# Interleaving the hidden-activation transposes with the gate/up product in the routed FFN's TensorE step

A Trainium2 kernel in raw Bass, reviewed for correctness before it was run.

## The reference

~~~python
import numpy as np
import jax
import jax.numpy as jnp
def _softmax(x, axis=-1):
    return jax.nn.softmax(x, axis=axis)
def _gelu(x):
    return jax.nn.gelu(x, approximate=True)
def _silu(x):
    return jax.nn.silu(x)
def _sigmoid(x):
    return jax.nn.sigmoid(x)
def _layernorm(x, axis=-1, eps=1e-05):
    m = jnp.mean(x, axis=axis, keepdims=True)
    v = jnp.var(x, axis=axis, keepdims=True)
    return (x - m) / jnp.sqrt(v + eps)
def _scatter_add(tgt, idx, src, axis=0):
    return tgt.at[idx].add(src)
def _segment_sum(src, seg, n):
    return jax.ops.segment_sum(src, seg, n)
kernel_name = 'mk_adaln_ffn_d1_seqx_r4_70ee34'
def setup_inputs(seed: int=0):
    np.random.seed(seed)
    _w = jnp.asarray
    def _rec_inputs():
        import jax
        import jax.numpy as jnp
        _rk = jax.random.key(seed)
        x = -0.000125 + 0.9999 * jax.random.normal(jax.random.fold_in(_rk, 1), (64, 64, 512), jnp.float32)
        _lenS = 64 - jax.random.randint(jax.random.fold_in(_rk, 7), (64,), 0, max(1, 64 // 4) + 1, jnp.int32)
        _lenS2 = 64 - jax.random.randint(jax.random.fold_in(_rk, 8), (64,), 0, max(1, 64 // 4) + 1, jnp.int32)
        itok_B_0_7 = jax.random.randint(jax.random.fold_in(_rk, 11), (64,), 0, 8, jnp.int32)
        fside_8xS_0 = -0.00162727 + 0.0609077 * jax.random.normal(jax.random.fold_in(_rk, 12), (8, 64), jnp.float32)
        return (x, itok_B_0_7, fside_8xS_0)
    x, itok_B_0_7, fside_8xS_0 = _rec_inputs()
    def _L0_cond_setup():
        import jax, jax.numpy as jnp
        import numpy as np
        B, C, T = (64, 64, 512)
        D, N = (64, 8)
        key = jax.random.key(seed)
        k_x, k_s, k_w, k_b = jax.random.split(key, 4)
        scale = 1.0 / np.sqrt(C)
        x = jax.random.normal(k_x, (B, C, T), dtype=jnp.float32)
        subjects = jax.random.randint(k_s, (B,), 0, N, dtype=jnp.int64)
        weights = jax.random.normal(k_w, (N, C, D), dtype=jnp.float32) * scale
        bias = jax.random.normal(k_b, (N, D), dtype=jnp.float32) * scale
        return {'x': x, 'subjects': subjects, 'weights': weights, 'bias': bias}
    _L0_cond_all = _L0_cond_setup()
    _L0_cond_in = {k: v for k, v in _L0_cond_all.items() if k in ('weights',)}
    del _L0_cond_all
    def _L0_ffn_setup():
        import jax, jax.numpy as jnp
        import numpy as np
        NUM_EXPERTS = 16
        TOP_K = 4
        N_GROUP = 4
        TOPK_GROUP = 2
        SCALING = 2.5
        def _route(x, gate_weight, expert_bias):
            logits = x @ gate_weight.T
            scores = jax.nn.sigmoid(logits)
            biased = scores + expert_bias[None, :]
            T = x.shape[0]
            gsz = NUM_EXPERTS // N_GROUP
            grp = biased.reshape(T, N_GROUP, gsz)
            top2, _ = jax.lax.top_k(grp, 2)
            group_scores = top2.sum(-1)
            _, gidx = jax.lax.top_k(group_scores, TOPK_GROUP)
            gmask = jax.nn.one_hot(gidx, N_GROUP, dtype=scores.dtype).sum(1)
            emask = jnp.repeat(gmask, gsz, axis=1)
            masked = jnp.where(emask > 0, biased, -jnp.inf)
            _, sel = jax.lax.top_k(masked, TOP_K)
            w = jnp.take_along_axis(scores, sel, axis=1)
            w = w / (w.sum(-1, keepdims=True) + 1e-20)
            return (w * SCALING, sel)
        def _moe(x, w, sel, gate_proj, up_proj, down_proj):
            cw = (jax.nn.one_hot(sel, NUM_EXPERTS, dtype=x.dtype) * w[..., None]).sum(1)
            def body(acc, inp):
                g, u, d, we = inp
                y = jax.nn.silu(x @ g.T) * (x @ u.T) @ d.T
                return (acc + we[:, None] * y, None)
            out, _ = jax.lax.scan(body, jnp.zeros_like(x), (gate_proj, up_proj, down_proj, cw.T))
            return out
        key = jax.random.key(seed)
        ks = jax.random.split(key, 9)
        B, S, H, I = (2, 256, 512, 256)
        w = lambda k, shape: jax.random.normal(k, shape, jnp.float32) * 0.02
        return {'hidden_states': jax.random.normal(ks[0], (B, S, H), jnp.float32), 'gate_weight': w(ks[1], (NUM_EXPERTS, H)), 'expert_bias': jnp.zeros((NUM_EXPERTS,), jnp.float32), 'gate_proj': w(ks[2], (NUM_EXPERTS, I, H)), 'up_proj': w(ks[3], (NUM_EXPERTS, I, H)), 'down_proj': w(ks[4], (NUM_EXPERTS, H, I)), 'shared_gate': w(ks[5], (I, H)), 'shared_up': w(ks[6], (I, H)), 'shared_down': w(ks[7], (H, I))}
    _L0_ffn_all = _L0_ffn_setup()
    _L0_ffn_in = {k: v for k, v in _L0_ffn_all.items() if k in ('gate_weight', 'expert_bias', 'gate_proj', 'up_proj', 'down_proj', 'shared_gate', 'shared_up', 'shared_down')}
    del _L0_ffn_all
    return {'x': x, 'itok_B_0_7': itok_B_0_7, 'fside_8xS_0': fside_8xS_0, 'L0_cond_weights': _L0_cond_in['weights'], 'L0_ffn_gate_weight': _L0_ffn_in['gate_weight'], 'L0_ffn_expert_bias': _L0_ffn_in['expert_bias'], 'L0_ffn_gate_proj': _L0_ffn_in['gate_proj'], 'L0_ffn_up_proj': _L0_ffn_in['up_proj'], 'L0_ffn_down_proj': _L0_ffn_in['down_proj'], 'L0_ffn_shared_gate': _L0_ffn_in['shared_gate'], 'L0_ffn_shared_up': _L0_ffn_in['shared_up'], 'L0_ffn_shared_down': _L0_ffn_in['shared_down']}
def reference(x, itok_B_0_7, fside_8xS_0, L0_cond_weights, L0_ffn_gate_weight, L0_ffn_expert_bias, L0_ffn_gate_proj, L0_ffn_up_proj, L0_ffn_down_proj, L0_ffn_shared_gate, L0_ffn_shared_up, L0_ffn_shared_down):
    import jax
    import jax.numpy as jnp
    def _L0_cond_ref(x, subjects, weights, bias):
        import jax, jax.numpy as jnp
        import numpy as np
        B, C, T = (64, 64, 512)
        D, N = (64, 8)
        w = weights[subjects]
        b = bias[subjects]
        out = jnp.einsum('bct,bcd->bdt', x, w)
        out = out + b[:, :, None]
        return out
    def _L0_ffn_ref(hidden_states, gate_weight, expert_bias, gate_proj, up_proj, down_proj, shared_gate, shared_up, shared_down):
        import jax, jax.numpy as jnp
        import numpy as np
        NUM_EXPERTS = 16
        TOP_K = 4
        N_GROUP = 4
        TOPK_GROUP = 2
        SCALING = 2.5
        def _route(x, gate_weight, expert_bias):
            logits = x @ gate_weight.T
            scores = jax.nn.sigmoid(logits)
            biased = scores + expert_bias[None, :]
            T = x.shape[0]
            gsz = NUM_EXPERTS // N_GROUP
            grp = biased.reshape(T, N_GROUP, gsz)
            top2, _ = jax.lax.top_k(grp, 2)
            group_scores = top2.sum(-1)
            _, gidx = jax.lax.top_k(group_scores, TOPK_GROUP)
            gmask = jax.nn.one_hot(gidx, N_GROUP, dtype=scores.dtype).sum(1)
            emask = jnp.repeat(gmask, gsz, axis=1)
            masked = jnp.where(emask > 0, biased, -jnp.inf)
            _, sel = jax.lax.top_k(masked, TOP_K)
            w = jnp.take_along_axis(scores, sel, axis=1)
            w = w / (w.sum(-1, keepdims=True) + 1e-20)
            return (w * SCALING, sel)
        def _moe(x, w, sel, gate_proj, up_proj, down_proj):
            cw = (jax.nn.one_hot(sel, NUM_EXPERTS, dtype=x.dtype) * w[..., None]).sum(1)
            def body(acc, inp):
                g, u, d, we = inp
                y = jax.nn.silu(x @ g.T) * (x @ u.T) @ d.T
                return (acc + we[:, None] * y, None)
            out, _ = jax.lax.scan(body, jnp.zeros_like(x), (gate_proj, up_proj, down_proj, cw.T))
            return out
        B, S, H = hidden_states.shape
        x = hidden_states.reshape(-1, H)
        w, sel = _route(x, gate_weight, expert_bias)
        out = _moe(x, w, sel, gate_proj, up_proj, down_proj)
        shared = jax.nn.silu(x @ shared_gate.T) * (x @ shared_up.T) @ shared_down.T
        return (out + shared).reshape(B, S, H)
    x = x + _L0_ffn_ref(_L0_cond_ref(x, itok_B_0_7, L0_cond_weights, fside_8xS_0), L0_ffn_gate_weight, L0_ffn_expert_bias, L0_ffn_gate_proj, L0_ffn_up_proj, L0_ffn_down_proj, L0_ffn_shared_gate, L0_ffn_shared_up, L0_ffn_shared_down)
    return x
_drawn_inputs = setup_inputs
def setup_inputs(seed=0):
    import zlib
    import numpy as np
    out = dict(_drawn_inputs(seed))
    spreads = {'L0_ffn_expert_bias': (0.0, 0.1)}
    factors = {'fside_8xS_0': 6.835}
    for name, (base, spread) in spreads.items():
        noise = np.random.default_rng([zlib.crc32(name.encode()), seed]).standard_normal(out[name].shape)
        drawn = base * np.exp(spread * noise) if base else spread * noise
        out[name] = jnp.asarray(drawn.astype(out[name].dtype))
    for name, factor in factors.items():
        out[name] = (out[name] * factor).astype(out[name].dtype)
    return out
~~~

## The kernel before

This version passed the check below.

Parts that the change does not touch are left out, as marked.

~~~python
from contextlib import ExitStack
import concourse.bass as bass
from concourse import mybir
F32 = mybir.dt.float32
F32R = mybir.dt.float32r
F16 = mybir.dt.float16
I32 = mybir.dt.int32
U32 = mybir.dt.uint32
ALU = mybir.AluOpType
ACT = mybir.ActivationFunctionType
AX = mybir.AxisListType
P = 128
B, C, H = 64, 64, 512
N = B * C
NT = N // P
E, TOPK = 16, 4
NG, GS, TOPG = 4, 4, 2
SCALING = 2.5
I = 256
HK, IK = H // P, I // P
UP = HK * 2 * I
EW = UP + IK * H
BC = 16
NB = NT // BC
LEAD = 8
BE = BC * E
SPLITS = 3
NS = 8
NR = (N * TOPK + E * (P - 1)) // P
NRP = NR + NR % 2
RING = 8
YRING = 8
AHEAD = 14
SHUFFLE_AHEAD = 10
EARLY_AHEAD = 8
H_RING = RING + YRING
H_LATE = 8
QUADS = 4
Q = P // QUADS
DUO_TILES = 2
SPREADS = QUADS + 1
WRING = 2 * RING
SP_PACK = 4
SP_BITS = 6
PAD_SETS = 8
PADS = PAD_SETS * P
PIECES = 3
PW = EW // PIECES
LAST_PIECE = (2 * SPLITS - 1) * PIECES - 1
ENTRIES = 2
PAIRS = ENTRIES * TOPK
DUO = 2
ENTRY_RING = 4
X_CHUNK = 4
BIG = 3.0e38
NRD = NRP // 2
ODD = 2.0 ** -12
ROUND = 1.5 * 2 ** 23
ROUTE_STEPS = {0: ("groups",), 1: ("best_groups",), 2: ("top_experts",), 3: ("first_weights",), 4: ("ties",),
# ... lines 60 to 62 left out
ENTRY_STEPS = {12: (0,), 13: (1,), 14: (2,), 15: (3,), 16: (4, 5), 17: (6, 7), 18: (8, 9), 19: (10, 11),
               20: (12, 13), 21: (14, 15)}
FILL_STEPS = {14: (0,), 15: (1,), 16: (2, 3), 17: (4, 5), 18: (6, 7), 19: (8, 9), 20: (10, 11), 21: (12, 13),
              22: (14, 15)}
N_GROUPS = NT // ENTRIES
PE_POS_FFN = {7: 1}
PE_WORDS = 15
PE_SP_WORDS = 16
SHARED_LOAD = 3
SHARED_HIGH = {6: 0, 7: 1, 8: 2}
SHARED_LOW = {11: 0, 13: 1, 15: 2}
DVE_COPIES = 18
KEPT_IN_X = RING
KEPT = 2 * EW // H
KEPT_ORDER = [k * (KEPT // 2) + 2 * j + i for j in range(PIECES) for k in range(2) for i in range(2)]
HIGHS = {18: (1, 0), 19: (1, 1), 22: (1, 2), 25: (2, 0), 29: (2, 1), NT: (2, 2)}
LOWS = {21: (1, 0), 23: (1, 1), 24: (1, 2), 26: (2, 0), 30: (2, 1), NT: (2, 2)}
GROUP = 4
RAW_LOADS = {15: 1, 16: 2, 23: 3, 31: 4}
WARM_UP = 8
DVE_HEAD = 77
SP_STEPS = 6
N_PAIRS = NT // 2
LATE_CONSTS = range(3, 8)
EIGHT = 8
SUBJECT_BITS = 3
X_PAIRS = RING // 2
LOGIT_TILES = P // Q
LOGIT_GROUPS = NT // LOGIT_TILES
X_COPIES = {1: 1, 5: 2, 9: 3, 13: 4, 17: 5, 21: 6, 25: 7}
FIRST_X_COPY = 15
DVE_HIGHS = 2
FIRST_X_COPIES = {16: (2, 3)}
PADS_CLEAR = 1
WEIGHTS_STORE = 3
FIRST_GATHER = 18
GATHERS = {18: (0, 1), 19: (2, 3, 4, 5), 20: (6, 7), 21: (8, 9), 22: (10, 11), 23: (12, 13)}
class Tile:
    def __init__(self, rnd, slot):
        self.rnd, self.slot = rnd, slot
    def __add__(self, d):
        return Tile(self.rnd + (self.slot + d) // RING, (self.slot + d) % RING)
    def done(self, d=0):
        return self.rnd * RING + (self.slot + d)
def tile_at(n):
# ... lines 108 to 120 left out
def build(nc, x, x_pairs, itok, fside, cond_w, gate_w, expert_bias, ffn_w, out):
    x_rows = x.rearrange("b c t -> (b c) t")
    h_rows = nc.dram_tensor("h_rows", [N + PADS, H + E], F32).ap()
    with ExitStack() as ctx:
        def sb(name, shape, dt=F32):
            return ctx.enter_context(nc.sbuf_tensor(name, shape, dt))
        def ps(name):
            return ctx.enter_context(nc.psum_tensor(name, [P, 512], F32))
        def sem(name):
            return ctx.enter_context(nc.semaphore(name))
# ... lines 131 to 155 left out
        with nc.sbuf_tensor("kept_w", [P, SPLITS * 2 * EW], F32) as kept_w:
# ... lines 157 to 159 left out
        with nc.sbuf_tensor("x_low", [P, RING * H], F32R) as x_low:
# ... lines 161 to 163 left out
        with nc.sbuf_tensor("tok_high", [P, RING * (H + E)], F32R) as tok_high:
# ... lines 165 to 167 left out
        with nc.sbuf_tensor("aT_low", [P, 2 * H], F32R) as aT_low:
# ... lines 169 to 176 left out
        with nc.sbuf_tensor("entry_high", [P, GROUP * H], F32R) as entry_high:
            pass
        entry_flat = sb("entry", [P, GROUP * H * 2], F16)
        with nc.sbuf_tensor("ties_low", [P, 3 * BC * (LEAD + E)], F32R) as ties_low:
# ... lines 181 to 237 left out
        ROWS = 13
# ... lines 239 to 347 left out
        SMALL = 2 * 16
        TURNS = (NR - RING) // (2 * RING) * 2
        FFN = (NT, NR - RING * TURNS - 2, TURNS, 2)
        PE_FFN = (NT, NR - RING * TURNS - 1, TURNS, 1)
        EARLY = (NT, 2 * RING, TURNS - 2, NR - RING * TURNS)
        LAST = NT + NR - 1
# ... lines 354 to 418 left out
        def _(sp):
# ... lines 420 to 446 left out
            def shuffle(t, n, w_slot, tiles):
                if n is None or n >= NT + RING:
                    sp.wait_ge(turned, t.done(tiles - NT - RING))
                    sp.sem_inc(sp_clear, 1)
                for k in range(tiles):
# ... lines 452 to 472 left out
            def routed_step(t, n):
                k = t.slot % SP_PACK
                if k == 0:
                    kept[:] = [sp.value_load(sp_word[0:1, bass.ds(
                        t.rnd * (RING // SP_PACK) + (t.slot // SP_PACK - NT // SP_PACK), 1)])]
                word = (kept[0] >> (SP_BITS * k)) & ((1 << SP_BITS) - 1)
                with sp.If(word):
                    turn = (word >> 1).with_bounds(min_val=0, max_val=E)
# ... lines 481 to 491 left out
                    sp.sem_inc(sp_clear, 1)
                sp.wait_ge(y_ready, t.done(1))
                sp.sem_inc(scatter_ok, 1)
            def step(t, n, j):
# ... lines 496 to 516 left out
        def _(pool):
# ... lines 518 to 522 left out
            pool.wait_ge(blank, 2)
            link(pool.affine_select(out=ident[:], in_=ident[:], compare_op=ALU.not_equal, fill=1.0,
                                    base=0, pattern=[[-1, P]], channel_multiplier=1))
            def iota(out_ap, pattern, base, per_partition):
# ... lines 527 to 556 left out
            for m in range(N_PAIRS):
                if m == 1:
                    pool.wait_ge(subjects_ready, 1)
                if m == 1 or m > 0 and m % 2 == 0:
                    word = pool.value_load(subject_word[0:1, m // 2:m // 2 + 1])
                for n, first, second in ((2 * m, 4 * m, 4 * m + 1), (2 * m + 1, 4 * m + 3, 4 * m + 2)):
# ... lines 563 to 590 left out
            for n in range(NT):
# ... lines 592 to 610 left out
                for r in GATHERS.get(n, ()):
                    if r == RING - GROUP:
                        pool.wait_ge(gu_done, NT - 2 * GROUP)
                    gather(r)
            for s in range(YRING):
# ... lines 616 to 622 left out
        def _(act):
# ... lines 624 to 635 left out
            def split_high(turn, j):
                raw, high, low = first_piece(turn, j)
                act.activation(high, raw, ACT.Copy).then_inc(high_ready, 1)
            def copy_xT(t, n):
                act.wait_ge(turned, t.done(1 - NT))
                act.wait_ge(gu_done, NT - GROUP if n == NT else t.done(-1))
                act.activation(xT_hi[:, t.slot % 2, :], psT[t.slot % 2][:], ACT.Copy).then_inc(xhi_ready, 1)
            def copy_shared_xT(n):
                g, j = divmod(n, GROUP)
# ... lines 645 to 653 left out
                if g >= 2 and j == 0:
                    act.wait_ge(gu_done, GROUP * (g - 1))
                if n == NT - GROUP:
                    act.wait_ge(table_done, N_GROUPS)
# ... lines 658 to 705 left out
            def copy_hidT(t, n):
                act.wait_ge(hid_xposed, t.done(1))
                if n is None or n >= 2:
                    act.wait_ge(down_done, t.done(-1))
                act.activation(hidT_hi[:, t.slot % 2, :], psH[:, 0:I], ACT.Copy).then_inc(hidhi_ready, 1)
            def copy_y(t, n):
                s = t.slot % YRING
                act.wait_ge(down_done, t.done(1))
                if n is None or n >= YRING:
                    act.wait_ge(scattered[s], y_round(t) * 16)
                else:
                    act.wait_ge(h_stored[RING + s], 16 * (NT // H_RING))
                act.activation(y_ring[:, s, :], psY[t.slot % 2][:], ACT.Copy).then_inc(y_ready, 1)
            def shared_silu(g, c):
                act.wait_ge(gu_done, GROUP * g + 2 * c + 1)
                if c == 1 and g > 0:
                    act.wait_ge(down_done, GROUP * g)
                elif c == 0 and g > 1:
                    act.wait_ge(down_done, GROUP * (g - 1))
                elif c == 0 and g == 1:
                    for k in range(2):
                        act.wait_ge(h_stored[k], 16 * (NT // H_RING))
                act.activation(shared_hid(g, c), psGU[0][:], ACT.Silu).then_inc(silu_ready, 2)
            def shared_hid_highs(g, c):
                act.wait_ge(hid_ready, GROUP * g + 2 * c + 2)
# ... lines 731 to 734 left out
            def split_ahead(n):
                turn, j = HIGHS[n]
                if j == 0:
                    act.wait_ge(raw_loaded, 16 * turn)
                act.wait_ge(gu_done, KEPT_IN_X + (turn - 1) * KEPT + (j + 1) * GROUP)
                split_high(turn, j)
            def shared_step(n):
# ... lines 742 to 765 left out
            def next_weights(t, word):
                turn = (word >> 8) & 31
                raw_piece, split_piece = word & 7, (word >> 3) & 31
                def piece(k):
                    raw, high, low = split_slot((raw_piece + k).with_bounds(min_val=0, max_val=2 * PIECES - 1),
                                                (split_piece + k).with_bounds(min_val=0, max_val=LAST_PIECE))
                    act.activation(high, raw, ACT.Copy).then_inc(high_ready, 1)
                with act.If(turn):
                    act.wait_ge(raw_loaded, turn * 16)
# ... lines 775 to 777 left out
                    with act.If(more_pieces):
                        act.wait_ge(down_done, t.done(-1))
                        piece(1)
                        with act.If(more_pieces >> 1):
# ... lines 782 to 785 left out
            def step(t, n, j):
# ... lines 787 to 791 left out
                if n != LAST:
                    word = act.value_load(act_word[0:1, bass.ds(t.done(-NT), 1)])
                else:
                    copy_hidT(t + -1, n - 1)
                act.wait_ge(gu_done, t.done(1))
                act.wait_ge(hid_ready, t.done(-1))
                act.activation(silu[:, t.slot % 2, :], psGU[t.slot % 2][:, 0:I], ACT.Silu
                               ).then_inc(silu_ready, 1)
                if n != NT and n != LAST:
                    copy_hidT(t + -1, None if n is None else n - 1)
                if n is None or n < LAST - 1:
                    copy_xT(t + 2, None if n is None else n + 2)
                if n == NT:
# ... lines 805 to 808 left out
                if n == NT + 2:
                    act.wait_ge(y_ready, NT)
                if n is None or NT + 2 <= n < LAST:
                    copy_y(t + -2, None if n is None else n - 2)
                if n != LAST:
# ... lines 814 to 817 left out
            run_tiles(act, *FFN, step)
            act.wait_ge(down_done, LAST - 1)
            for k in range(IK):
                act.wait_ge(hid_xposed, LAST + 1 + k)
                act.activation(last_hidT(hidT_hi, k), last_hid_bank(k), ACT.Copy).then_inc(hidhi_ready, 1)
            act.wait_ge(y_ready, LAST - 1)
            for n in (LAST - 1, LAST):
                copy_y(tile_at(n), n)
        @block.tensor
        def _(pe):
# ... lines 828 to 831 left out
            def bias():
                pe.wait_ge(subj_ready, 1)
                subj = subj1h[:, :].rearrange("n (c two) -> n two c", two=2)
                for half in range(2):
                    mm = pe.matmul(psH[:, half * NT:(half + 1) * NT], fside2[:], subj[:, half, :],
                                   start=True, stop=True)
                mm.then_inc(bias_ps, 1)
            def transposes(dst, src, parts):
                for k in range(parts):
                    mm = pe.transpose(dst[:, k * P:(k + 1) * P], src[:, k * P:(k + 1) * P], ident[:])
                return mm
            def positions(b):
# ... lines 844 to 854 left out
            def group_logits(g):
# ... lines 856 to 858 left out
                if g > 0:
                    pe.wait_ge(scored, g)
                for k in range(HK):
                    for j in range(LOGIT_TILES):
                        mm = pe.matmul(psLT[j * Q:(j + 1) * Q, :], gate_sb[:, k * Q:(k + 1) * Q],
                                       kept_xT(g * LOGIT_TILES + j)[:, k * P:(k + 1) * P],
                                       start=(k == 0), stop=(k == HK - 1), tile_position=(0, j * Q))
                mm.then_inc(logits_done, 1)
            def turn_logits(g):
                pe.wait_ge(logitsT_ready, g + 1)
                if g > 0:
                    pe.wait_ge(scored, g)
                pe.transpose(psL, logitsT[:], ident[:]).then_inc(logits_turned, 1)
            def cond(m):
                at = m % X_PAIRS * 2
# ... lines 874 to 886 left out
            def turn_h(n):
                pe.wait_ge(h_ready, n + 1)
                if n >= 2:
                    pe.wait_ge(a_xT_ready, n - 1)
                transposes(psT[n % 2], h_row(n), HK).then_inc(a_xposed, 1)
            for m in range(N_PAIRS + 1):
                if m < N_PAIRS:
                    cond(m)
                if m == 0:
                    bias()
                if m >= 1:
                    for n in (2 * m - 2, 2 * m - 1):
                        turn_h(n)
                g, phase = divmod(m - 2, 2)
                if 0 <= g < LOGIT_GROUPS - 1 and phase == 1:
                    if g == 0:
                        pe.wait_ge(small_loaded, SMALL)
                    group_logits(g)
                elif 1 <= g < LOGIT_GROUPS and phase == 0:
                    turn_logits(g - 1)
            positions(0)
            group_logits(LOGIT_GROUPS - 1)
            turn_logits(LOGIT_GROUPS - 1)
            def word_tables():
                pe.wait_ge(tables_ready, 1)
                def sums(at, *terms):
                    for k, (column, rows_e) in enumerate(terms):
                        mm = pe.matmul(psT[0][0:1, at:at + rows_e.shape[1]], column, rows_e[:, :],
                                       start=(k == 0), stop=(k == len(terms) - 1))
                    return mm
                def col(k):
                    return e_cols[:, k:k + 1]
                sums(0, (col(ACT_K), preparing), (place_k[:, 0:1], piece_no), (col(ACT_MORE), prep_ends[:, 0:NR]))
                sums(NR, (part_no[0:E, 0:1], running), (col(DVE_K), preparing), (place_k[:, 1:2], piece_no),
                     (col(DVE_MORE), prep_ends[:, 0:NR]))
                sums(2 * NR, (col(PE_K), running))
                sums(3 * NR, (part_no[0:E, 0:1], takes)).then_inc(words_summed, 1)
            def sp_table():
                pe.matmul(psT[1][0:1, 0:NRP], e_cols[:, USED:USED + 1], first[:], start=True, stop=False)
                pe.matmul(psT[1][0:1, 0:NRP], raw_col[:], prep_ends[:], start=False, stop=True
                          ).then_inc(sp_words_summed, 1)
            def spread_limits():
                pe.wait_ge(limits_ready, 1)
                pe.matmul(psT[1][:, NRP:2 * NRP - 1], limits[:], running[:], start=True, stop=True
                          ).then_inc(limits_spread, 1)
            def xpose_hid(t, n):
                pe.wait_ge(hid_ready, t.done(1))
                if n is None or n >= 1:
                    pe.wait_ge(hidT_ready, t.done())
                transposes(psH, hid[:, t.slot % 2, :], IK).then_inc(hid_xposed, 1)
            def weights(t, n):
                word = pe.value_load(pe_word[0:1, bass.ds(t.done(-NT), 1)])
                at = pe.snap((word >> 6).with_bounds(min_val=0, max_val=SPLITS - 1) * (2 * EW))
                return lambda col: split_w[:, bass.ds(at + col, H)], word & 63
            def split_product(dst, high, low, slot, parts, w, col):
                for k in range(parts):
                    c = slice(k * P, (k + 1) * P)
                    for a, at in ((high, 0), (high, EW), (low, 0)):
                        mm = pe.matmul(dst, a[:, slot, c], w(at + col + k * H), start=(k == 0 and a is high and at == 0),
                                       stop=(k == parts - 1 and a is low))
                return mm
            def gate_up(t, n, w, needed):
                if needed is not None:
                    pe.wait_ge(low_done, needed)
                pe.wait_ge(xT_ready, t.done(1))
                if n == NT:
                    pe.wait_ge(silu_ready, NT)
                else:
                    pe.wait_ge(hid_ready, t.done(-1))
                split_product(psGU[t.slot % 2][:], xT_hi, xT_lo, t.slot % 2, HK, w, 0).then_inc(gu_done, 1)
            def down(t, n, w):
                pe.wait_ge(hidT_ready, t.done(1))
                if n is None or n >= 2:
                    pe.wait_ge(y_ready, t.done(-1))
                split_product(psY[t.slot % 2][:], hidT_hi, hidT_lo, t.slot % 2, IK, w, UP).then_inc(down_done, 1)
            def fill_slots(g):
                pe.wait_ge(entry_ready, g + 1)
                if g == 0:
                    pe.wait_ge(pos_read, NB)
                s = g % ENTRY_RING
                for q in range(PAIRS):
                    d, half = q // DUO, q % DUO
                    mm = pe.matmul(psM[:, 0:NRD], lane1h[:, s, d, :, half], entry[:, s, d, :, half],
                                   start=(g == 0 and q == 0), stop=(g == N_GROUPS - 1 and q == PAIRS - 1),
                                   skip_group_check=True)
                mm.then_inc(table_done, 1)
            def shared_product(g, c, up):
                col = up * I + c * P
                for k in range(HK):
                    high, low = group_high(g)[:, :, k * P:(k + 1) * P], group_low(g, k)
                    in_four = psGU[up][:].rearrange("p (t q) -> p t q", q=P)
                    as_low = in_four if len(low.shape) == 3 else psGU[up][:].rearrange("p (a i q) -> p a i q", a=2, q=P)
                    w = k * H + col
                    pe.matmul(in_four, split_w[:, w:w + P], high, start=(k == 0), stop=False)
                    pe.matmul(as_low, split_w[:, w:w + P], low, start=False, stop=False)
                    mm = pe.matmul(in_four, split_w[:, EW + w:EW + w + P], high, start=False, stop=(k == HK - 1))
                return mm
            def shared_down(g, j):
                n = GROUP * g + j
                if j == 0:
                    pe.wait_ge(hidT_ready, GROUP * (g + 1))
                if n >= 2:
                    pe.wait_ge(y_ready, n - 1)
                token = slice(j * P, (j + 1) * P)
                for c in range(IK):
                    low = shared_hid_low(g, c)
                    for a, at in ((shared_hid_high(g, c), 0), (shared_hid_high(g, c), EW), (low, 0)):
                        w = at + UP + c * H
                        mm = pe.matmul(psY[n % 2][:], a[:, token], split_w[:, w:w + H], start=(c == 0 and a is not low and at == 0),
                                       stop=(c == IK - 1 and a is low))
                mm.then_inc(down_done, 1)
            def shared_step(n):
                g, part = divmod(n, GROUP)
                if part == 0:
                    pe.wait_ge(xT_ready, GROUP * (g + 1))
                    if g > 0:
                        pe.wait_ge(silu_ready, GROUP * g)
                    shared_product(g, 0, 0).then_inc(gu_done, 1)
                elif part == 1:
                    if g > 0:
                        pe.wait_ge(hid_ready, GROUP * g)
                    shared_product(g, 0, 1).then_inc(gu_done, 1)
                    if g > 0:
                        shared_down(g - 1, 0)
                elif part == 2:
                    if g > 0:
                        for j in range(1, GROUP):
                            shared_down(g - 1, j)
                else:
                    pe.wait_ge(silu_ready, GROUP * g + 2)
                    shared_product(g, 1, 0).then_inc(gu_done, 1)
                    if n in PE_POS_FFN:
                        positions(PE_POS_FFN[n])
                    pe.wait_ge(hid_ready, GROUP * g + 2)
                    shared_product(g, 1, 1).then_inc(gu_done, 1)
                if n == PE_WORDS:
                    word_tables()
                elif n == PE_SP_WORDS:
                    sp_table()
                    spread_limits()
                for e in FILL_STEPS.get(n, ()):
                    fill_slots(e)
            pe.wait_ge(h_ready, NT)
            pe.wait_ge(low_done, PIECES)
            for n in range(NT):
                shared_step(n)
            pe.wait_ge(scored, LOGIT_GROUPS)
            pe.sem_inc(hid_xposed, NT)
            pe.wait_ge(words_ready, 1)
            kept = []
            def step(t, n, j):
                if j == 0:
                    kept.clear()
                at, needed = weights(t, n)
                kept.append(at)
                if n == LAST:
                    down(t + -2, n - 2, weights(t + -2, n - 2)[0])
                    xpose_hid(t + -1, n - 1)
                    gate_up(t, n, kept[-1], needed)
                    return
                gate_up(t, n, kept[-1], needed)
                if n == NT:
                    for k in range(GROUP):
                        shared_down(NT // GROUP - 1, k)
                else:
                    xpose_hid(t + -1, None if n is None else n - 1)
                if n is None or n >= NT + 2:
                    down(t + -2, None if n is None else n - 2,
                         kept[-3] if j >= 2 else weights(t + -2, None if n is None else n - 2)[0])
            def xpose_last_hid():
                pe.wait_ge(hid_ready, LAST + 1)
                for k in range(IK):
                    pe.transpose(last_hid_bank(k), hid[:, tile_at(LAST).slot % 2, k * P:(k + 1) * P], ident[:]
                                 ).then_inc(hid_xposed, 1)
            def last_downs(w, last_w):
                slot = tile_at(LAST - 1).slot % 2
                pe.wait_ge(hidT_ready, LAST)
                pe.wait_ge(y_ready, LAST - 2)
                for k in range(IK):
                    for a, at in ((hidT_hi, 0), (hidT_hi, EW), (hidT_lo, 0)):
                        if k == IK - 1 and a is hidT_lo:
                            xpose_last_hid()
                        mm = pe.matmul(psY[slot][:], a[:, slot, k * P:(k + 1) * P], w(at + UP + k * H),
                                       start=(k == 0 and a is hidT_hi and at == 0), stop=(k == IK - 1 and a is hidT_lo))
                mm.then_inc(down_done, 1)
                slot = tile_at(LAST).slot % 2
                pe.wait_ge(y_ready, LAST - 1)
                for k in range(IK):
                    pe.wait_ge(hidhi_ready, LAST + 1 + k)
                    pe.matmul(psY[slot][:], last_hidT(hidT_hi, k), last_w(UP + k * H), start=(k == 0), stop=False)
                    pe.matmul(psY[slot][:], last_hidT(hidT_hi, k), last_w(EW + UP + k * H), start=False, stop=False)
                    pe.wait_ge(hidT_ready, LAST + 1 + k)
                    mm = pe.matmul(psY[slot][:], last_hidT(hidT_lo, k), last_w(UP + k * H), start=False, stop=(k == IK - 1))
                mm.then_inc(down_done, 1)
            run_tiles(pe, *PE_FFN, step)
            last_downs(weights(tile_at(LAST - 1), LAST - 1)[0], kept[-1])
        @block.vector
        def _(v):
            count = [0]
            def put(ins):
                count[0] += 1
                ins.then_inc(dve, 1)
            def settle():
                v.wait_ge(dve, count[0])
            def link(ins):
                put(ins)
                settle()
            def tt(o, a, b, op):
                put(v.tensor_tensor(o, a, b, op))
            def ts(o, a, s1, s2, op0, op1=None):
                if op1 is None:
                    put(v.tensor_scalar(o, a, s1, s2, op0))
                else:
                    put(v.tensor_scalar(o, a, s1, s2, op0, op1))
# ... lines 1101 to 1106 left out
            def over_chunks(ap, chunks):
                return ap.unsqueeze(1).to_broadcast([ap.shape[0], chunks, ap.shape[1]])
            v.memset(ident[:], 0.0).then_inc(blank, 1)
            v.memset(ones[:], 1.0).then_inc(blank, 1)
            v.memset(zeros[:], 0.0).then_inc(blank, 1)
# ... lines 1112 to 1137 left out
            for half in range(2):
                a, b = half * C, half * C + C
                v.tensor_copy(bias_tok[a:b, :], psH[a:b, half * NT:(half + 1) * NT]).then_inc(bias_ready, 1)
            settle()
            def split_low(turn, j):
                raw, high, low = first_piece(turn, j)
                v.wait_ge(high_ready, PIECES * turn + j + 1)
                v.tensor_tensor(low, raw, high.bitcast(F32), ALU.subtract).then_inc(low_done, 1)
            for n in range(DVE_COPIES):
                v.wait_ge(a_xposed, n + 1)
# ... lines 1148 to 1196 left out
            def chosen_experts(b):
                equal = ties[0][:, :, LEAD:]
                for src, dst, d in ((1, 2, 2), (2, 1, 4), (1, 2, 8)):
                    tt(ties[dst][:, :, LEAD:], ties[src][:, :, LEAD:], ties[src][:, :, LEAD - d:-d], ALU.add)
                    settle()
                order_ok = ties[1][:, :, LEAD:]
# ... lines 1203 to 1208 left out
            def count_slots(b):
                counts = [mask[:, b, :, :], *cum_part]
                for src, dst, d in ((0, 1, 1), (1, 2, 2), (2, 1, 4), (1, 2, 8)):
                    tt(counts[dst][:, LEAD:, :], counts[src][:, LEAD:, :], counts[src][:, LEAD - d:-d, :], ALU.add)
                    settle()
                v.tensor_tensor(cum[:, b * BC + 1:(b + 1) * BC + 1, :], counts[2][:, LEAD:, :],
# ... lines 1215 to 1323 left out
            def expert_columns():
                tt(e_prod[:], e_rows[0:E, :, :], ident[0:E, 0:E].unsqueeze(1).to_broadcast([E, ROWS, E]), ALU.mult)
                tt(raw_prod[:], sp_raw[0:E, :], ident[0:E, 0:E], ALU.mult)
                settle()
                put(v.tensor_reduce(e_cols[:], e_prod[:], AX.X, ALU.add))
                put(v.tensor_reduce(raw_col[:], raw_prod[:], AX.X, ALU.add))
                settle()
            def tile_tables():
                tiles = iota_tile[0:E, 0:NR]
                def col(k):
                    return e_cols[:, k:k + 1]
                ts(begun[:], tiles, col(START), col(USED), ALU.is_ge, ALU.mult)
                ts(over[:], tiles, col(END), col(NOT_LAST), ALU.is_ge, ALU.mult)
                ts(first[:], iota_tile[0:E, :], col(START), None, ALU.is_equal)
                ts(from_prep[:], tiles, col(PREP), None, ALU.is_ge)
                ts(prep_ends[:], iota_tile[0:E, :], col(PREP_END), None, ALU.is_equal)
                ts(takes[:], iota_tile[0:E, 0:E + SPLITS + 2], col(TURN), None, ALU.is_equal)
                v.tensor_scalar(limits[:], ones[0:E, :], col(LIMIT), None, ALU.mult).then_inc(limits_ready, 1)
                settle()
                tt(running[:], begun[:], over[:], ALU.subtract)
                stt(preparing[:], tiles, col(PREP_END), from_prep[:], ALU.is_le, ALU.mult)
                settle()
                v.scalar_tensor_tensor(out=piece_no[:], in0=tiles, scalar=col(PREP), in1=preparing[:],
                                       op0=ALU.subtract, op1=ALU.mult).then_inc(tables_ready, 1)
                settle()
# ... lines 1349 to 1392 left out
            def make_entries(g):
                if g == 0:
                    v.wait_ge(consts, 3)
                if g == 0:
                    v.wait_ge(gu_done, KEPT_IN_X)
                if g >= ENTRY_RING:
                    v.wait_ge(table_done, g - ENTRY_RING + 1)
# ... lines 1400 to 1433 left out
            def split_x(t):
                v.wait_ge(xhi_ready, t.done(1))
                v.tensor_tensor(xT_lo[:, t.slot % 2, :], psT[t.slot % 2][:], xT_hi[:, t.slot % 2, :].bitcast(F32),
                                ALU.subtract).then_inc(xT_ready, 1)
            def split_shared_x(n):
# ... lines 1439 to 1447 left out
            def shared_mix(g, c):
                v.wait_ge(silu_ready, GROUP * g + 2 * c + 2)
                v.wait_ge(gu_done, GROUP * g + 2 * c + 2)
                hid_c = shared_hid(g, c)
                v.tensor_tensor(hid_c, hid_c, psGU[1][:], ALU.mult).then_inc(hid_ready, 2)
            def split_shared_hid(g, c):
                v.wait_ge(hidhi_ready, GROUP * g + 2 * c + 2)
                hid_c = shared_hid(g, c)
                v.tensor_tensor(shared_hid_low(g, c), hid_c, shared_hid_high(g, c).bitcast(F32), ALU.subtract
                                ).then_inc(hidT_ready, 2)
            def shared_step(n):
                g, part = divmod(n, GROUP)
# ... lines 1460 to 1488 left out
            def turn_x(t):
                v.wait_ge(xT_ready, t.done(-1))
                v.wait_ge(shuffled[t.slot // DUO_TILES], (t.rnd - (NT // RING - 1)) * 16 * SPREADS)
                v.transpose(psT[t.slot % 2][:].rearrange("p (k b j) -> p k j b", k=HK, j=QUADS),
                            x_duo[:, t.slot // DUO_TILES, :, t.slot % DUO_TILES, :].rearrange(
                                "p j (k a) -> p k j a", k=HK)).then_inc(turned, 1)
            def split_hid(t):
                v.wait_ge(hidhi_ready, t.done(1))
                v.tensor_tensor(hidT_lo[:, t.slot % 2, :], psH[:, 0:I], hidT_hi[:, t.slot % 2, :].bitcast(F32),
                                ALU.subtract).then_inc(hidT_ready, 1)
            def mix(t, n, w_slot, expert):
                v.wait_ge(silu_ready, t.done(1))
                if n is None or n >= 2:
                    v.wait_ge(hid_xposed, t.done(-1))
                half = t.slot % 2
                gate, up = silu[:, half, :], psGU[half][:, I:2 * I]
                v.scalar_tensor_tensor(out=hid[:, half, :], in0=gate, scalar=w_ring[:, w_slot, bass.ds(expert, 1)],
                                       in1=up, op0=ALU.mult, op1=ALU.mult).then_inc(hid_ready, 1)
            def next_weights(word):
                level = (word >> 12) & 63
                raw_piece, split_piece = (word >> 4) & 7, (word >> 7) & 31
                def piece(k):
                    raw, high, low = split_slot((raw_piece + k).with_bounds(min_val=0, max_val=2 * PIECES - 1),
                                                (split_piece + k).with_bounds(min_val=0, max_val=LAST_PIECE))
                    v.wait_ge(high_ready, level + k)
                    v.sem_inc(dve_clear, 1)
                    v.tensor_tensor(low, raw, high.bitcast(F32), ALU.subtract).then_inc(low_done, 1)
                with v.If(level):
                    piece(0)
# ... lines 1518 to 1620 left out
            def copy_y(t):
                s = t.slot % YRING
                v.wait_ge(down_done, t.done(1))
                v.wait_ge(y_ready, t.done())
                v.wait_ge(scattered[s], y_round(t) * 16)
                v.tensor_copy(y_ring[:, s, :], psY[t.slot % 2][:]).then_inc(y_ready, 1)
            first_word = []
            for n in range(NT):
                shared_step(n)
            run_tiles(v, *EARLY, step, DVE_HEAD)
            for k in range(IK):
                v.wait_ge(hidhi_ready, LAST + 1 + k)
                v.tensor_tensor(last_hidT(hidT_lo, k), last_hid_bank(k), last_hidT(hidT_hi, k).bitcast(F32), ALU.subtract
                                ).then_inc(hidT_ready, 1)
def kernel(x, itok_B_0_7, fside_8xS_0, L0_cond_weights, L0_ffn_gate_weight, L0_ffn_expert_bias,
           L0_ffn_gate_proj, L0_ffn_up_proj, L0_ffn_down_proj, L0_ffn_shared_gate, L0_ffn_shared_up,
# ... lines 1637 to 1654 left out
    arrays = {
# ... lines 1656 to 1658 left out
        "fside": np.tile(np.asarray(fside_8xS_0), (1, 2)),
        "cond_w": np.tile(np.asarray(L0_cond_weights).transpose(1, 0, 2).reshape(C, NS * C), (2, 1)),
        "gate_w": np.ascontiguousarray(np.pad(columns(np.asarray(L0_ffn_gate_weight)[None])[0],
                                              ((0, 0), (0, 0), (0, Q - E))).reshape(P, HK * Q)),
        "expert_bias": np.tile(np.asarray(L0_ffn_expert_bias), (P, 1)),
# ... lines 1664 to 1666 left out
    args = [nc.dram_tensor(n, a.shape, mybir.dt.from_np(a.dtype), kind="ExternalInput").ap()
            for n, a in arrays.items()]
    out = nc.dram_tensor("out", [N + PADS, H], F32, kind="ExternalOutput").ap()
# ... lines 1670 to 1673 left out
~~~

## The change

The routed FFN step on TensorE used to run the whole gate/up product of tile t and then both 128-column transposes of tile t-1's hidden activations. This version places the first transpose between the second and third contraction blocks of the gate/up product and leaves the second directly after it. `xpose_hid` is split into `xpose_first`, which carries the waits, and `xpose_second`, which carries the `hid_xposed` increment. `split_product` gains a `between` table of callbacks keyed by contraction block, and the first routed tile and the last tile keep their old order.

~~~diff
--- before.py
+++ after.py
@@ -928,38 +928,44 @@
             def spread_limits():
                 pe.wait_ge(limits_ready, 1)
                 pe.matmul(psT[1][:, NRP:2 * NRP - 1], limits[:], running[:], start=True, stop=True
                           ).then_inc(limits_spread, 1)
-            def xpose_hid(t, n):
+            def xpose_first(t):
                 pe.wait_ge(hid_ready, t.done(1))
-                if n is None or n >= 1:
-                    pe.wait_ge(hidT_ready, t.done())
-                transposes(psH, hid[:, t.slot % 2, :], IK).then_inc(hid_xposed, 1)
+                pe.wait_ge(hidT_ready, t.done())
+                pe.transpose(psH[:, 0:P], hid[:, t.slot % 2, 0:P], ident[:])
+            def xpose_second(t):
+                pe.transpose(psH[:, P:2 * P], hid[:, t.slot % 2, P:2 * P], ident[:]).then_inc(hid_xposed, 1)
+            def xpose_hid(t):
+                xpose_first(t)
+                xpose_second(t)
             def weights(t, n):
                 word = pe.value_load(pe_word[0:1, bass.ds(t.done(-NT), 1)])
                 at = pe.snap((word >> 6).with_bounds(min_val=0, max_val=SPLITS - 1) * (2 * EW))
                 return lambda col: split_w[:, bass.ds(at + col, H)], word & 63
-            def split_product(dst, high, low, slot, parts, w, col):
+            def split_product(dst, high, low, slot, parts, w, col, between):
                 for k in range(parts):
+                    if k in between:
+                        between[k]()
                     c = slice(k * P, (k + 1) * P)
                     for a, at in ((high, 0), (high, EW), (low, 0)):
                         mm = pe.matmul(dst, a[:, slot, c], w(at + col + k * H), start=(k == 0 and a is high and at == 0),
                                        stop=(k == parts - 1 and a is low))
                 return mm
-            def gate_up(t, n, w, needed):
+            def gate_up(t, n, w, needed, between):
                 if needed is not None:
                     pe.wait_ge(low_done, needed)
                 pe.wait_ge(xT_ready, t.done(1))
                 if n == NT:
                     pe.wait_ge(silu_ready, NT)
                 else:
                     pe.wait_ge(hid_ready, t.done(-1))
-                split_product(psGU[t.slot % 2][:], xT_hi, xT_lo, t.slot % 2, HK, w, 0).then_inc(gu_done, 1)
-            def down(t, n, w):
+                split_product(psGU[t.slot % 2][:], xT_hi, xT_lo, t.slot % 2, HK, w, 0, between).then_inc(gu_done, 1)
+            def down(t, n, w, between):
                 pe.wait_ge(hidT_ready, t.done(1))
                 if n is None or n >= 2:
                     pe.wait_ge(y_ready, t.done(-1))
-                split_product(psY[t.slot % 2][:], hidT_hi, hidT_lo, t.slot % 2, IK, w, UP).then_inc(down_done, 1)
+                split_product(psY[t.slot % 2][:], hidT_hi, hidT_lo, t.slot % 2, IK, w, UP, between).then_inc(down_done, 1)
             def fill_slots(g):
                 pe.wait_ge(entry_ready, g + 1)
                 if g == 0:
                     pe.wait_ge(pos_read, NB)
@@ -1039,21 +1045,22 @@
                     kept.clear()
                 at, needed = weights(t, n)
                 kept.append(at)
                 if n == LAST:
-                    down(t + -2, n - 2, weights(t + -2, n - 2)[0])
-                    xpose_hid(t + -1, n - 1)
-                    gate_up(t, n, kept[-1], needed)
+                    down(t + -2, n - 2, weights(t + -2, n - 2)[0], {})
+                    xpose_hid(t + -1)
+                    gate_up(t, n, kept[-1], needed, {})
                     return
-                gate_up(t, n, kept[-1], needed)
                 if n == NT:
+                    gate_up(t, n, kept[-1], needed, {})
                     for k in range(GROUP):
                         shared_down(NT // GROUP - 1, k)
-                else:
-                    xpose_hid(t + -1, None if n is None else n - 1)
+                    return
+                gate_up(t, n, kept[-1], needed, {2: lambda: xpose_first(t + -1)})
+                xpose_second(t + -1)
                 if n is None or n >= NT + 2:
                     down(t + -2, None if n is None else n - 2,
-                         kept[-3] if j >= 2 else weights(t + -2, None if n is None else n - 2)[0])
+                         kept[-3] if j >= 2 else weights(t + -2, None if n is None else n - 2)[0], {})
             def xpose_last_hid():
                 pe.wait_ge(hid_ready, LAST + 1)
                 for k in range(IK):
                     pe.transpose(last_hid_bank(k), hid[:, tile_at(LAST).slot % 2, k * P:(k + 1) * P], ident[:]
~~~

## The check

The check is the build for the chip, then a run in the instruction-level simulator with its race detector on. The run must end, and the outputs must be finite and agree with the reference within bounds. The ways it can end:

A. it passes
B. a data race: two accesses to the same memory (SBUF, PSUM or DRAM) that nothing orders, a PSUM bank conflict among them
C. a semaphore race: a wait that different increments can meet, or an increment or clear that is not ordered with a wait and can change what the wait sees
D. deadlock or hang: instructions wait on each other for ever, whether the build finds the cycle, the simulator stops, or the run times out
E. NaN or inf turns up in an output or on the way
F. wrong values: finite, but they differ from the reference by more than the check allows
G. a read of memory that was never written or still holds another tile's data, or an access out of bounds
H. the build refuses the kernel: no space, an operand or instruction that the hardware rules do not allow, or a check of the builder such as low-precision accumulation
I. the chip stops the program with an error

## The review, before the run

**Deadlock (highest risk).** `gu_done` for tile t now comes after the waits `hid_ready >= t` and `hidT_ready >= t-1` (t as a tile index). These stand for `mix(t-1)` and the low split of tile t-2. Neither may depend on gate_up(t).
- `mix(t-1)` needs `silu_ready` for t-1. ScalarE issues that silu in step t-1 after `act.wait_ge(gu_done, t.done(1))`, which is gate_up(t-1). It also needs `hid_xposed >= t-2`, which PE step t-2 gives.
- `split_hid(t-2)` needs `hidhi_ready >= t-1`. ScalarE's `copy_hidT(t + -1, ...)` in step t-1 gives it, after `hid_xposed >= t-1` from PE step t-1 and `down_done >= t-3` from PE step t-2.
- ScalarE's later work in step t-1 also stays behind PE step t-1. `copy_xT(t+1)` needs `gu_done >= t`, and `copy_y(t-3)` needs down(t-3). The shown `down_done` wait in `next_weights` asks for down(t-3).
- The remaining way to a cycle is VectorE running `mix(t)` before `split_hid(t-2)`. The VectorE step body is not shown, so this place deserves the least trust.
- Such an order would have stalled the old PE step behind silu, mix and split after every gate/up product. At `n == LAST` the old code already runs `xpose_hid` before `gate_up`, so that tile needs the same dependency.

**First routed trip, n = NT+1 = 33.** `xpose_first` waits for `hid_ready >= 33`, which is `mix(NT)`, and it follows silu of gate_up(NT). It also waits for `hidT_ready >= 32`. `split_shared_hid` adds 2 for each of two chunks over eight groups, which makes 32. The last `shared_down` has already waited for that value. `hid_xposed` starts from `pe.sem_inc(hid_xposed, NT)`.

**Step n = NT.** The new `return` skips a second `gate_up`, the transpose and `down`. None of these ran there before: there was one `gate_up` call, `xpose_hid` stood under `else`, and `down` required `n >= NT + 2`.

**Dropped condition.** `if n is None or n >= 1` was true at every call, because `xpose_hid` was called only with None or values of at least NT.

**psH reuse.** The first transpose still follows every gate_up wait and both transpose waits. `hidT_ready` for t-2 implies that VectorE's `split_hid` has read psH. Through `hidhi_ready` it also implies that ScalarE's copy has finished. Moving the write earlier in PE order loses no ordering edge.

**Completion of the first transpose.** It carries no increment of its own. Consumers wait on `hid_xposed`, raised by the second transpose. The Trainium skill's "TensorE: Matmul & The Clock Gate" states that matmuls start and complete in program order, so the later increment covers the earlier write. Other groups here already rely on that, with one increment on the last matmul.

**hid reuse.** `mix(t+1)` overwrites the slot of t-1 only after `hid_xposed >= t`, which now follows `xpose_second`.

**Open accumulation group.** psGU holds a partial sum while the transpose writes psH. The Trainium skill's "PSUM — Partial Sum Buffer" limits a start flag's clear to its own bank and quadrants. Each PSUM tensor here is `[P, 512]` fp32, a full bank, so psGU's bits survive. `last_downs` already transposes inside an open product.

**Counts.** There is still one `gu_done`, one `hid_xposed` and one `down_done` per applicable tile, except that `xpose_last_hid` raises `hid_xposed` on each of its two transposes for tile `LAST`. `HK` is 4, so key 2 fires exactly once. Without it the first half would never be written.

**Indices and closures.** Columns `0:P` and `P:2 * P` match the old loop with `IK` = 2. The lambda runs inside the same call, so `t` is right. All callers of `split_product`, `gate_up` and `down` pass the new argument.

**Builder and numerics.** Operands, dtypes and start/stop flags are unchanged. Register expressions in the mid-product waits add a little pressure beside the snapped weight offsets. The arithmetic order within each bank is unchanged.

Chances: A 89%, B 2%, C 1%, D 5%, E 0.5%, F 0.5%, G 0.5%, H 1%, I 0.5%.

Forecast: A

## The result

The version passed the check. It also gave the right result on a Trainium2 chip.

## Why

The change moves one TensorE write into an open product and makes `gu_done` depend on two more waits. Number the tiles from 0 and look at PE step t.

**No cycle through `gu_done`.** In PE order, `xpose_first(t-1)` now comes before the increment of `gu_done` for tile t. It waits for `hid_ready >= t` and `hidT_ready >= t-1`.
- The holder of the first is `mix(t-1)`. It waits for `silu_ready`, and ScalarE issues that silu after `act.wait_ge(gu_done, t.done(1))` for tile t-1. That is the previous PE step. Its `hid_xposed` wait needs count t-2, which PE step t-2 gives, or `pe.sem_inc(hid_xposed, NT)` in the first two such trips.
- The holder of the second is `split_hid(t-2)`. It waits for `hidhi_ready` from `copy_hidT`, which needs `hid_xposed >= t-1` from PE step t-1.

Both chains, as far as they are shown, therefore end in earlier PE work. A wait in either chain on tile t's `gu_done` would have closed a cycle.

**psH.** In the routed steps each half is written only after both waits in `xpose_first`. `split_hid` reads psH and raises `hidT_ready` after waiting for ScalarE's `hidhi_ready`, so both readers of tile t-2 are finished. Had the waits moved to `xpose_second`, no edge shown would have kept the first transpose from overwriting or colliding with those reads.

**One increment for two transposes.** `.then_inc(hid_xposed, 1)` sits on the second. `copy_hidT` reads `psH[:, 0:I]`, both halves, so an increment on the first would have released it too soon. The first needs none, because TensorE matmuls complete in program order, as the Trainium skill's "TensorE: Matmul & The Clock Gate" states. The old `transposes` helper relied on the same rule.

**The open sum in psGU.** `ps` allocates `[P, 512]` fp32, one full bank per tensor, so a start flag in psH clears no bit of psGU. A packing of both into one bank could have turned an addition into an overwrite. `last_downs` already held transposes inside an open product, and the version before the change passed with it.

**Counts at the edges.**
- The new `return` at `n == NT` keeps a second `gate_up` and the two transposes from running there. Without it, `gu_done` and `hid_xposed` would each be raised once more and later waits could pass one tile early.
- The next tile, 33, waits for `hidT_ready >= 32`. Eight groups of two chunks at 2 each give 32.
- At `LAST` the old order stands, with an empty table.

**The callback key.** `HK` is `H // P` = 4, so `between` fires once at k = 2. A key outside 0 to 3 would never fire. The first half of psH would keep whatever it held before, and the two waits would be lost with it.

**What is not settled.** The VectorE step body is left out, so the order of `mix`, `split_hid` and the weight splits is not seen. The pass shows that the run ended, and so that this order allows the new dependency in the trips that ran. It does not show by how much. None of the slips named here was run, and no timing is shown, so any gain from the interleaving is not established.

## On a chip

The simulator pass alone leaves open whether real engine timing would spoil the result; PSUM bank conflicts are among the data races that the check itself looks for. The stated right result on a Trainium2 chip answers this for that run, and nothing shown gives its speed.

## The review in hindsight

The forecast was right. The step that decided it was the deadlock trace: the review followed `mix(t-1)` and `split_hid(t-2)` back through ScalarE and found each shown wait met by an earlier PE step. The psH and `hid_xposed` checks then closed the race and early-release risks by line.

One argument was weaker than the rest. "Such an order would have stalled the old PE step behind silu, mix and split after every gate/up product" is a remark about speed, and a slow order can still be a legal one. It does not exclude that order. The precedent at `n == LAST` covers one tile only. The review did mark this as the place of least trust and kept its largest failing chance for D, which fits the lines that were left out.

## What to carry to other kernels

When work is moved ahead of an instruction that raises a semaphore, list the moved work's waits and trace each holder back; none may need the increment that now comes later. When a pair of writes is split, keep the data and buffer-reuse waits before the first and the completion increment on the last; on TensorE that single increment rests on matmuls completing in program order. Before putting a start-flagged write inside an open accumulation, check that the two lie in different PSUM banks or quadrants. Recount the first and last trips, where the moved piece is skipped or kept in its old place.
